# Decoder layer with causal attention, context mixing and a routed expert network

A Trainium2 kernel in raw Bass, and a series of changes to it. Each change is traced through the code, then its result is given.

The kernel runs one decoder layer over 16 tiles of 128 tokens, with a separate program for each engine and counted semaphores as the only order between them. A software pipeline of 24 steps carries the tiles through projection, attention, context mixing, two normalizations and the choice of an expert, in six groups of tiles. The eight PSUM banks are shared by purpose: scores in banks 0 to 3, turned probabilities in bank 4, output projection and routing in bank 5, attention values and small products in bank 6, and transposes in bank 7. Steps from 16 on move the small group products to banks 0, 1 and 3. After the loop, token rows are fetched by expert from DRAM in 23 slots, and the tensor, scalar and vector engines run the expert network on them.

## The inputs

The reference program's inputs, by name, type and shape:

~~~text
x: float32 [32, 64, 128]
ctx_1024: float32 [32, 64, 128]
L0_attn_wq_sem: float32 [128, 64]
L0_attn_wk_sem: float32 [128, 64]
L0_attn_wq_geo: float32 [128, 64]
L0_attn_wk_geo: float32 [128, 64]
L0_attn_wv: float32 [128, 128]
L0_attn_wo: float32 [128, 128]
L0_attn_k_sem_null: float32 [64]
L0_attn_k_geo_null: float32 [64]
L0_attn_v_null: float32 [128]
L0_xattn_Wq: float32 [128, 128]
L0_xattn_bq: float32 [128]
L0_xattn_Wk: float32 [128, 128]
L0_xattn_bk: float32 [128]
L0_xattn_Wv: float32 [128, 128]
L0_xattn_bv: float32 [128]
L0_xattn_Wo: float32 [128, 128]
L0_xattn_bo: float32 [128]
L0_ffn_W1: float32 [8, 128, 512]
L0_ffn_b1: float32 [8, 512]
L0_ffn_W2: float32 [8, 512, 128]
L0_ffn_b2: float32 [8, 128]
L0_ffn_Wr: float32 [128, 8]
L0_ffn_br: float32 [8]
~~~

## The kernel

This version passes the check below. Parts that the changes do not touch are left out, as marked.

~~~python
from contextlib import ExitStack
import numpy as np
import concourse.bass as bass
from concourse import mybir
ALU = mybir.AluOpType
ACT = mybir.ActivationFunctionType
AX = mybir.AxisListType
F32 = mybir.dt.float32
BF16 = mybir.dt.bfloat16
I32 = mybir.dt.int32
U32 = mybir.dt.uint32
P = 128
B, T, D = 32, 64, 128
H, HD = 16, 8
E, F = 8, 512
NT = B * T // P
BPT = P // T
EPS = 1e-5
STRIPS, HPS = 4, 4
FC = F // P
SLOTS = (NT * P + E * (P - 1)) // P
PAD_ROWS = NT + 1
REGION = PAD_ROWS * P
ROW = D + 2
NO_TOKEN = 1 << 20
WROW = F + FC
SCALE = 0.5
RING = 6
PAIR = 2 * (HD + 1)
KW = T + 1
EXT = D + E
UCOLS = E + 2 * BPT * 4
CHUNK = 3
CONSTS = [("ident", 128), ("cos8", 8), ("sin4", 4), ("strip_head", 4), ("causal", T),
# ... lines 35 to 41 left out
NCONST = _at
FIRST_CONSTS, SECOND_CONSTS = COL["center"][0], COL["tap_of"][0]
def routed_at(t):
    return max(t + 2, 5 + t // 2)
class Group:
    def __init__(self, n, first, size):
        self.n, self.first, self.size = n, first, size
        self.tiles, self.span = range(first, first + size), slice(first, first + size)
        self.ready = routed_at(first + size - 1)
        self.parts = (size + 1) // 2
        self.wide_before = 0
    def part(self, k):
        return slice(self.first + 2 * k, min(self.first + 2 * k + 2, self.first + self.size))
GROUPS = [Group(0, 0, 4), Group(1, 4, 4), Group(2, 8, 2), Group(3, 10, 2), Group(4, 12, 2), Group(5, 14, 2)]
for _g in GROUPS[1:]:
    _g.wide_before = GROUPS[_g.n - 1].wide_before + (GROUPS[_g.n - 1].parts > 1)
LAST = GROUPS[-1]
STEPS = LAST.ready + 7
def due(step, lag):
    return [g for g in GROUPS if g.ready + lag == step]
def routed_in(step):
    return [t for t in range(NT) if routed_at(t) == step]
class Tile:
    def __init__(self, c, i=None, U=1):
        self.c, self.i, self.U = c, i, U
        self.n = c if i is None else i * U + c
    def __add__(self, k):
        return Tile(self.c + k, self.i, self.U)
    def ring(self, size):
        return self.c % size
    def turn(self, size):
        return self.c // size if self.i is None else self.i * (self.U // size) + self.c // size
# ... lines 74 to 80 left out
def decoder_layer(nc, a, out):
    with ExitStack() as ctx:
        def sb(name, shape, dt=F32):
            return ctx.enter_context(nc.sbuf_tensor(name, shape, dt))
        def sem(name):
            return ctx.enter_context(nc.semaphore(name))
        rows_dram = nc.dram_tensor("token_rows", (E * REGION + P, ROW), F32, kind="Internal").ap()
        ps = ctx.enter_context(nc.psum_tensor("ps", [P, 8, 512], F32))
# ... lines 89 to 96 left out
        wr, br_bc = sb("wr", [P, E]), sb("br_bc", [P, E])
        w1, w2 = sb("w1", [P, RING, WROW]), sb("w2", [P, E * FC * D])
        b2_bc = sb("b2_bc", [P, E * D])
        x_all, ctxT = sb("x_all", [P, NT, D]), sb("ctxT", [P, B * T])
        pad_rows = sb("pad_rows", [P, PAD_ROWS, ROW])
        token_ids = sb("token_ids", [P, NT], I32)
        def const(name, parts=P):
            lo, hi = COL[name]
            return consts[0:parts, lo:hi]
        ident = const("ident")
        tri_b, ones_b = cb[:, 0:P], cb[:, P:2 * P]
        ident_b, causal_b = cb[:, 2 * P:3 * P], cb[:, 3 * P:3 * P + KW]
        region_b = cb[:, 3 * P + KW:3 * P + KW + 4 * E]
        vnull = sb("vnull", [P, H * (HD + 1)])
        wvoT, wqc, bvo_col = sb("wvoT", [P, P]), sb("wqc", [P, P]), sb("bvo_col", [P, 1])
        wvo, bvo = sb("wvo", [P, EXT]), sb("bvo", [P, EXT])
        sk_taps = sb("sk_taps", [P, B, 8])
        x_route, a_route = sb("x_route", [P, NT, UCOLS]), sb("a_route", [P, NT, UCOLS])
        mean_bias = sb("mean_bias", [P, NT, 8])
        routed = sb("routed", [P, NT, UCOLS])
        xT = sb("xT", [P, NT, P])
        roped, rope_b = sb("roped", [P, 4, 256]), sb("rope_b", [P, 4, 128])
        qkT, k4 = sb("qkT", [P, 2, 2 * P]), sb("k4", [P, 2, BPT, HPS, KW])
        v_blocks = sb("v_blocks", [P, 4, BPT * 8 * PAIR])
        row_max = sb("row_max", [P, 2, H])
        probs, null_e = sb("probs", [P, 2, H * T + H]), sb("null_e", [P, 2, H])
        probsT = sb("probsT", [P, 2, 8, P])
        null_v = sb("null_v", [P, 2, H * (HD + 1)])
        rden, attn, attnT = sb("rden", [P, 2, H]), sb("attn", [P, 2, P]), sb("attnT", [P, NT, P])
        y_all = sb("y_all", [P, NT, D])
        x1, y2 = sb("x1", [P, NT, D + UCOLS]), sb("y2", [P, NT, EXT])
        stats, mv = sb("stats", [P, NT, 6]), sb("mv", [P, NT, 2])
        square_sum = sb("square_sum", [P, NT])
        var_eps, rstd, shift = sb("var_eps", [P, 2, NT]), sb("rstd", [P, 2, NT]), sb("shift", [P, NT])
        sumT, skT = sb("sumT", [P, B]), sb("skT", [P, B])
        w_max, w_rec, w_sum = sb("w_max", [P, NT]), sb("w_rec", [P, NT]), sb("w_sum", [P, NT])
        w_tok, w_taps = sb("w_tok", [P, NT, 8]), sb("w_taps", [P, 4, 8, 8])
        w_perm, w_norm = sb("w_perm", [P, NT, 8]), sb("w_norm", [P, NT, 8])
        circ, cw = sb("circ", [P, NT, P]), sb("cw", [P, NT, EXT])
        rows = sb("rows", [P, NT, ROW])
        lg, lmax, lex = sb("lg", [P, NT, E]), sb("lmax", [P, NT]), sb("lex", [P, NT, E])
        lsum, eqr, first, onehot = sb("lsum", [P, NT]), sb("eqr", [P, NT, E]), sb("first", [P, NT]), sb("onehot", [P, NT, E], BF16)
        slot_f, slots = sb("slot_f", [P, NT, E]), sb("slots", [P, NT], U32)
        cnt, over, ntile = sb("cnt", [P, E]), sb("over", [P, E, 16]), sb("ntile", [P, E])
        tmp64, end_t = sb("tmp64", [P, E, E]), sb("end_t", [P, E])
        jump, jumps, row_f, row_at = sb("jump", [P, E]), sb("jumps", [P, SLOTS, E]), sb("row_f", [P, SLOTS]), sb("row_at", [P, SLOTS], I32)
        ge = sb("ge", [P, SLOTS, E])
        e_f, e_i = sb("e_f", [P, SLOTS]), sb("e_i", [P, SLOTS], I32)
        gelu_first = sb("gelu_first", [P, 1])
        g_rows = sb("g_rows", [P, RING, ROW])
        z_token = sb("z_token", [P, RING, 1], I32)
# ... lines 148 to 150 left out
        S = {name: sem(name) for name in """
# ... lines 152 to 158 left out
            cw_done cw_taken cw_ready ranks_in
            routed_done routed_ready agg_ready eps_ready rstd_ready shift_ready x1_ready scaled_ready
            mean_done m_max m_sub m_exp m_sum m_rec taps_ready perm_ready wnorm_ready circ_ready
            mix_a_done mix_b_done y2_a_ready y2_b_ready squared
            eps2_ready rstd2_ready x2_ready lg_ready lmax_ready ld_ready lex_ready
            lsum_ready gate_ready eqr_ready first_ready onehot_ready ranks_done counts_done ranks_taken
# ... lines 165 to 169 left out
        X_LOADS = [(0, 1), (1, 2), (2, 3), (3, 4), (4, 8), (8, 12), (12, 16)]
        x_in = [S[f"x_in{k}"] for k, (lo, hi) in enumerate(X_LOADS) for _ in range(lo, hi)]
        def count_first(eng, *values):
            values = [v if isinstance(v, int) else eng.to_reg(v) for v in values]
            eng.wait_ge(S["consts_in"], 16)
            return values if len(values) > 1 else values[0]
        class SlotValues:
            def __init__(self, eng, name, table, highest):
                self.eng, self.table, self.highest = eng, table, highest
                self.regs = [eng.alloc_register(f"{name}{r}") for r in range(RING)]
            def load(self, first, n=RING):
                regs = [self.regs[(first.c + k) % RING] for k in range(n)]
                self.eng.reg_load(regs, self.table[0:1, bass.ds(first.n, n)])
            def of(self, t):
                return nc.snap(self.regs[t.ring(RING)], min_val=0, max_val=self.highest)
# ... lines 185 to 187 left out
        w1_in = [S[f"w1_in{r}"] for r in range(RING)]
        strips_ps = ps[:, 0:STRIPS, 0:HPS * KW].rearrange("p s (h k) -> p s h k", k=KW)
        turned_ps = ps[:, 4, :]
        wo_ps, routed_ps = ps[:, 5, 256:384], ps[:, 5, 384:512]
        attn_ps, free6 = ps[:, 6, 0:H * (HD + 1)], ps[:, 6, 144:512]
        qkT_ps, v_ps, attnT_ps = ps[:, 7, 0:256], ps[:, 7, 256:384], ps[:, 7, 384:512]
        counts_ps = ps[:, 2, 0:E]
        def proj_ps(t):
            return ps[:, {1: 6, 2: 4}.get(t, 5), 0:256]
        def alone(step):
            return step >= NT
        def mean_ps(g):
            return ps[:, 0, 0:8 * g.size] if alone(g.ready + 1) else free6[:, 272:272 + 8 * g.size]
        def mix_ps(g, k):
            n = EXT * (g.part(k).stop - g.part(k).start)
            return ps[:, 1, 0:n] if alone(g.ready + 3) else free6[:, 0:n]
        def ranks_ps(g):
            return ps[:, 3, 0:E * g.size] if alone(g.ready + 6) else free6[:, 304:304 + E * g.size]
        block = ctx.enter_context(nc.Block())
        @block.sync
        def _(sp):
            def load_x(k):
                lo, hi = X_LOADS[k]
                sp.dma_start(xT[:, lo:hi, :], a["xT"][:, lo * P:hi * P].rearrange("d (t p) -> d t p", p=P)).then_inc(S[f"x_in{k}"], 16)
# ... lines 212 to 231 left out
            def fill_region(e):
                region = rows_dram[e * REGION:(e + 1) * REGION, :].rearrange("(p k) w -> p k w", k=PAD_ROWS)
                sp.dma_start(region, pad_rows[:, :, :]).then_inc(S["pads_in"], 16)
            sp.wait_ge(S["pads_made"], 2)
            sp.dma_start(rows_dram[E * REGION:, :], pad_rows[:, 0, :]).then_inc(S["pads_in"], 16)
            for e in range(E):
                fill_region(e)
            sp.dma_start(w2[:, :], a["w2"]).then_inc(S["ffn_in"], 16)
            sp.dma_start(b2_bc[:, :], a["b2"].partition_broadcast(P)).then_inc(S["ffn_in"], 16)
            slot_rows = SlotValues(sp, "row", row_at, E * REGION)
            slot_experts = SlotValues(sp, "w1_of", e_i, E - 1)
            def load_rows(t, static):
                r = t.ring(RING)
                if not static or t.c >= RING:
                    sp.wait_ge(S["token_taken"], t.n - (RING - 1))
                sp.dma_start(g_rows[:, r, :], rows_dram[bass.ds(slot_rows.of(t), P), :]).then_inc(gathered[r], 16)
            def load_w1(t, static):
                r = t.ring(RING)
                if not static or t.c >= RING:
                    sp.wait_ge(S["gel_ready"], (t.n - (RING - 1)) * 2)
                sp.dma_start(w1[:, r, :], a["w1"][bass.ds(slot_experts.of(t) * P, P), :]).then_inc(w1_in[r], 16)
# ... lines 253 to 277 left out
        def _(pool):
            def rope_add(t):
                pool.wait_ge(S["rope_b_done"], t + 1)
                r = t % 4
                ra = roped[:, r, :].rearrange("p (h c) -> p h c", c=HD)[:, :, 0:4]
                nc.gpsimd.tensor_tensor(ra, ra, rope_b[:, r, :].rearrange("p (h c) -> p h c", c=4), ALU.add).then_inc(S["rope_done"], 1)
# ... lines 284 to 297 left out
            def inverse_std(g):
                pool.wait_ge(S["eps_ready"], g.n + 1)
                nc.gpsimd.tensor_tensor(rstd[:, 0, g.span], var_eps[:, 0, g.span], const("minus_half")[:, g.span], ALU.pow).then_inc(S["rstd_ready"], 1)
            def scale_routed(g):
                pool.wait_ge(S["rstd_ready"], g.n + 1)
                pool.wait_ge(S["routed_ready"], g.ready - routed_at(0) + 1)
                nc.gpsimd.tensor_tensor(x1[:, g.span, D:], routed[:, g.span, :], rstd[:, 0, g.span].unsqueeze(2).to_broadcast([P, g.size, UCOLS]),
                                        ALU.mult).then_inc(S["scaled_ready"], 1)
            def second_inverse_std(g):
                pool.wait_ge(S["squared"], g.first + g.size)
                nc.gpsimd.tensor_scalar(var_eps[:, 1, g.span], square_sum[:, g.span], 1.0 / D, EPS, ALU.mult, ALU.add).then_inc(S["eps2_ready"], 1)
                pool.wait_ge(S["eps2_ready"], g.n + 1)
                nc.gpsimd.tensor_tensor(rstd[:, 1, g.span], var_eps[:, 1, g.span], const("minus_half")[:, g.span], ALU.pow).then_inc(S["rstd2_ready"], 1)
            def context_bias(c):
                pool.wait_ge(S["cw_taken"], c + 1)
                cw_c = cw[:, CHUNK * c:min(CHUNK * c + CHUNK, NT), :]
                nc.gpsimd.tensor_tensor(cw_c, cw_c, bvo[:, :].unsqueeze(1).to_broadcast(list(cw_c.shape)), ALU.add).then_inc(S["cw_ready"], 1)
# ... lines 315 to 390 left out
            def finish_tile(t, static):
                deviation(t + 1)
                store(t)
# ... lines 394 to 398 left out
        def _(pe):
            def project(t):
                pe.wait_ge(x_in[t], 16)
                if t >= 3:
                    pe.wait_ge(S["rope_b_done"], t)
                if t >= 7:
                    pe.wait_ge(S["wo_used"], t - 6)
                nc.tensor.matmul(proj_ps(t), xT[:, t, :], wqk[:, :], start=True, stop=True).then_inc(S["proj_done"], 1)
            def turn_qk(t):
                r = t % 4
                pe.wait_ge(S["rope_done"], t + 1)
                if t >= 1:
                    pe.wait_ge(S["v_ready"], t)
                if t >= 5:
                    pe.wait_ge(S["attnT_ready"], t - 4)
                nc.tensor.transpose(qkT_ps[:, 0:128], roped[:, r, 0:128], ident)
                nc.tensor.transpose(qkT_ps[:, 128:256], roped[:, r, 128:256], ident)
                for b in range(BPT):
                    for half in range(2):
                        heads = wv[:, :].rearrange("d (g two w) -> d two g w", two=2, w=HD)[:, half, :, :]
                        last = nc.tensor.matmul(v_ps[64 * half:64 * half + 64, b * T:(b + 1) * T], xT[:, t, b * T:(b + 1) * T],
                                                heads, start=True, stop=True)
                last.then_inc(S["v_done"], 1)
            def scores(t):
                r = t % 2
                if t >= 1:
                    pe.wait_ge(used[0], t)
                    pe.wait_ge(used[1], t)
                for s in range(STRIPS):
                    for b in range(BPT):
                        k = b if s < 2 else 1 - b
                        rows_k = slice(64 * k, 64 * k + 64)
                        nc.tensor.matmul(ps[b * T:(b + 1) * T, s, 0:HPS * KW], ident_b[rows_k, rows_k],
                                         causal_b[rows_k, :].unsqueeze(1).to_broadcast([T, HPS, KW]),
                                         start=True, stop=False, skip_group_check=True)
                pe.wait_ge(S["k4_ready"], t + 1)
                for s in range(STRIPS):
                    rows_s = slice(32 * s, 32 * s + 32)
                    for b in range(BPT):
                        last = nc.tensor.matmul(ps[b * T:(b + 1) * T, s, 0:HPS * KW], qkT[rows_s, r, b * T:(b + 1) * T],
                                                k4[rows_s, r, b, :, :].rearrange("p h k -> p (h k)"),
                                                start=False, stop=True, skip_group_check=True)
                last.then_inc(S["scored"], 1)
            def turn_probs(t, half):
                r = t % 2
                pe.wait_ge(used[half], t + 1)
                if t + half >= 1:
                    pe.wait_ge(S["probsT_ready"], t * 2 + half)
                for c in range(4 * half, 4 * half + 4):
                    last = nc.tensor.transpose(turned_ps[:, (c % 4) * P:(c % 4 + 1) * P], probs[:, r, c * P:(c + 1) * P], ident)
                last.then_inc(S["probsT_done"], 1)
            def mix_values(t):
# ... lines 451 to 453 left out
                for c in range(8):
                    for b in range(BPT):
                        at = PAIR * (8 * b + c)
                        last = nc.tensor.matmul(ps[b * T:(b + 1) * T, 6, PAIR * c:PAIR * (c + 1)], probsT[:, r, c, b * T:(b + 1) * T],
                                                v_blocks[:, t % 4, at:at + PAIR], start=True, stop=True)
                last.then_inc(S["attn_done"], 1)
            def turn_attn(t):
                pe.wait_ge(S["attn_ready"], t + 1)
                pe.wait_ge(S["v_ready"], min(t + 5, NT))
                if t >= 1:
                    pe.wait_ge(S["attnT_ready"], t)
                nc.tensor.transpose(attnT_ps, attn[:, t % 2, :], ident).then_inc(S["attnT_done"], 1)
            def project_out(t):
                pe.wait_ge(S["attnT_ready"], t + 1)
                if t >= 1:
                    pe.wait_ge(S["wo_used"], t)
                pe.wait_ge(S["rope_b_done"], min(t + 6, NT))
                nc.tensor.matmul(wo_ps, attnT[:, t, :], wo[:, :], start=True, stop=True).then_inc(S["wo_done"], 1)
# ... lines 472 to 485 left out
            def context_keys():
                pe.wait_ge(S["ctx_sums"], 4)
                pe.wait_ge(S["folds2_ready"], 2)
                nc.tensor.matmul(free6[:, 0:B], xattn_w[:, 1, :], sumT[:, :], start=True, stop=True).then_inc(S["sk_done"], 1)
            def route_of_x():
                pe.wait_ge(S["sk_taps_ready"], 1)
                nc.tensor.matmul(free6[:, 0:256], wqc[:, :], sk_taps[:, :, :].rearrange("p b c -> p (b c)"), start=True, stop=True).then_inc(S["x_route_done"], 1)
            def route_of_attn():
                pe.wait_ge(S["x_route_ready"], 1)
                nc.tensor.matmul(free6[:, 0:256], woT[:, :], x_route[:, :, E:], start=True, stop=True).then_inc(S["a_route_done"], 1)
            def query_bias():
                pe.wait_ge(S["bq_ready"], 1)
                pe.wait_ge(S["a_route_ready"], 1)
                for b in range(BPT):
                    last = nc.tensor.matmul(ps[b * T:(b + 1) * T, 6, 144:272], cols[:, 1:2].to_broadcast([P, T]),
                                            sk_taps[:, :, :].rearrange("p (t b) c -> p b t c", b=BPT)[:, b, :, :], start=True, stop=True)
                last.then_inc(S["bias_done"], 1)
            def context(c, t):
# ... lines 504 to 506 left out
                for k, i in enumerate(range(CHUNK * c, min(CHUNK * c + CHUNK, NT))):
                    last = nc.tensor.matmul(turned_ps[:, k * EXT:(k + 1) * EXT], ctxT[:, i * P:(i + 1) * P], wvo[:, :], start=True, stop=True)
                last.then_inc(S["cw_done"], 1)
            def route(tiles):
                pe.wait_ge(S["x_route_ready"], 1)
                pe.wait_ge(S["a_route_ready"], 1)
                for k, t in enumerate(tiles):
                    out_t = routed_ps[:, k * UCOLS:(k + 1) * UCOLS]
                    nc.tensor.matmul(out_t, attnT[:, t, :], a_route[:, t, :], start=True, stop=False)
                    last = nc.tensor.matmul(out_t, xT[:, t, :], x_route[:, t, :], start=False, stop=True)
                last.then_inc(S["routed_done"], 1)
            def means(g):
                if alone(g.ready + 1):
                    pe.wait_ge(S["m_sub"], g.n)
                pe.wait_ge(S["bias_ready"], 1)
                out_g = mean_ps(g)
                nc.tensor.matmul(out_g, ident, mean_bias[:, g.span, :].rearrange("p t c -> p (t c)"), start=True, stop=False, skip_group_check=True)
                pe.wait_ge(S["scaled_ready"], g.n + 1)
                for b in range(BPT):
# ... lines 526 to 529 left out
            def mix_context(g, k, done):
                if alone(g.ready + 3):
                    pe.wait_ge(S["y2_a_ready"], g.n)
                pe.wait_ge(S["cw_ready"], -(-(g.first + g.size) // CHUNK))
# ... lines 534 to 537 left out
            def ranks(g):
                if alone(g.ready + 6):
                    pe.wait_ge(S["ranks_taken"], g.n)
                pe.wait_ge(S["ranks_in"], 1)
# ... lines 542 to 554 left out
                last.then_inc(S["ranks_done"], 1)
                if g is LAST:
                    for t in g.tiles:
                        last = nc.tensor.matmul(counts_ps, ones_b, onehot[:, t, :], start=False, stop=(t == NT - 1))
                    last.then_inc(S["counts_done"], 1)
            def second_turn_read(t):
                for g in due(t, 1):
                    pe.wait_ge(S["m_sub"], g.n + 1)
                for g in due(t, 3):
                    pe.wait_ge(S["y2_a_ready"], g.n + 1)
            def first_turn_read(t):
                if 1 <= t < NT + 1:
                    pe.wait_ge(S["attn_ready"], t)
                for g in due(t, 4):
                    if g.parts > 1:
                        pe.wait_ge(S["y2_b_ready"], g.wide_before + 1)
                for g in due(t, 6):
                    pe.wait_ge(S["ranks_taken"], g.n + 1)
            pe.wait_ge(S["wqk_in"], 16)
            project(0)
            project(1)
            pe.wait_ge(S["consts_in"], 16)
            pe.wait_ge(S["wv_in"], 16)
            turn_qk(0)
            project(2)
            pe.wait_ge(S["mask_ready"], 1)
            pe.wait_ge(S["knull_ready"], 1)
            scores(0)
            turn_qk(1)
            project(3)
            turn_qk(2)
            for t in range(STEPS):
                if 2 <= t < NT + 2:
                    turn_attn(t - 2)
                if 2 <= t and CHUNK * (t - 2) < NT:
                    context(t - 2, t)
                if t + 1 < NT:
                    scores(t + 1)
                if t == 0:
                    pe.wait_ge(S["rope_b_done"], 3)
                if t <= NT:
                    second_turn_read(t - 1)
                    first_turn_read(t - 1)
                if t == 0:
                    weight_folds()
                if t == 1:
                    centered_folds()
                if t == 2:
                    context_keys()
                if t == 3:
                    route_of_x()
                if t == 4:
                    route_of_attn()
                if t == 5:
                    query_bias()
                if t == 6:
                    pe.wait_ge(S["bias_ready"], 1)
                for g in due(t, 6):
                    ranks(g)
                for g in due(t, 4):
                    if g.parts > 1:
                        mix_context(g, 1, "mix_b_done")
                if 1 <= t < NT + 1:
                    mix_values(t - 1)
                if t < NT:
                    if 2 <= t and CHUNK * (t - 2) < NT:
                        pe.wait_ge(S["cw_taken"], t - 1)
                    turn_probs(t, 0)
                if t + 3 < NT:
                    turn_qk(t + 3)
                if t < NT:
                    turn_probs(t, 1)
                if routed_in(t - 1):
                    pe.wait_ge(S["routed_ready"], t - routed_at(0))
                if 2 <= t < NT + 2:
                    project_out(t - 2)
                if routed_in(t):
                    route(routed_in(t))
                if t + 4 < NT:
                    project(t + 4)
                if not alone(t) and (due(t, 1) or due(t, 3)):
                    first_turn_read(t)
                for g in due(t, 1):
                    means(g)
                for g in due(t, 3):
                    mix_context(g, 0, "mix_a_done")
            def gxT_ps(r):
                return ps[:, 4 + r, 0:P]
            def y_ps(r):
                return ps[:, 6 + r, 0:D]
            def hT_ps(r, c):
                return ps[:, 2 * r + c // 2, (c % 2) * P:(c % 2 + 1) * P]
            def turn_rows(t):
                pe.wait_ge(gathered[t.ring(RING)], (t.turn(RING) + 1) * 16)
                nc.tensor.transpose(gxT_ps(t.ring(2)), g_rows[:, t.ring(RING), 0:D], ident).then_inc(S["gxT_done"], 1)
            def up(t):
                r, q = t.ring(2), t.ring(RING)
                pe.wait_ge(S["gxT_ready"], t.n + 1)
                pe.wait_ge(w1_in[q], (t.turn(RING) + 1) * 16)
                if t.i is not None or t.c >= 2:
                    pe.wait_ge(S["gel_ready"], (t.n - 1) * 2)
                for c in range(FC):
                    last = nc.tensor.matmul(hT_ps(r, c), w1[:, q, c * P:(c + 1) * P], gxT[:, r, :], start=True, stop=True)
                    if c % 2 == 1:
                        last.then_inc(S["up_done"], 1)
            def down(t, static):
                r = t.ring(2)
                e = experts.of(t)
                if not static or t.c >= 2:
                    pe.wait_ge(S["z_a"], t.n - 1)
                for c in range(FC):
                    if c % 2 == 0:
                        pe.wait_ge(S["gel_ready"], t.n * 2 + 1 + c // 2)
                    last = nc.tensor.matmul(y_ps(r), gelT[:, r, c * P:(c + 1) * P], w2[:, bass.ds(e * (FC * D) + c * D, D)],
                                            start=(c == 0), stop=(c == FC - 1))
                last.then_inc(S["down_done"], 1)
            pe.wait_ge(S["e_ready"], 1)
            pe.wait_ge(S["ffn_in"], 32)
            experts = SlotValues(pe, "w2_of", e_i, E - 1)
            experts.load(Tile(0), 2)
            pe.wait_ge(S["row_at_ready"], 1)
            for _ in range(3):
                nc.tensor.matmul(ps[:, 7, :], ident, w2[:, 0:512], start=True, stop=True)
            turn_rows(Tile(0))
            turn_rows(Tile(1))
            up(Tile(0))
            turn_rows(Tile(2))
            def expert_step(t, static):
                if not static or t.c + 1 < SLOTS:
                    up(t + 1)
                if not static or t.c + 3 < SLOTS:
                    turn_rows(t + 3)
                down(t, static)
            expert_step(Tile(0), True)
            expert_step(Tile(1), True)
            n0 = (SLOTS - 2 - 3) // RING
            with pe.Fori(0, n0) as i:
                experts.load(Tile(2, i, RING))
                for c in range(2, 2 + RING):
                    expert_step(Tile(c, i, RING), False)
            rest = 2 + RING * n0
# ... lines 696 to 699 left out
        def _(act):
            def copy(o, i):
                return nc.scalar.activation(o, i, ACT.Copy)
# ... lines 703 to 707 left out
            def take_probsT(t, half):
                act.wait_ge(S["probsT_done"], t * 2 + 1 + half)
                nc.scalar.activation(probsT[:, t % 2, 4 * half:4 * half + 4, :].rearrange("p a b -> p (a b)"), turned_ps,
                                     ACT.Exp, scale=SCALE).then_inc(S["probsT_ready"], 1)
            def take_attnT(t):
                act.wait_ge(S["attnT_done"], t + 1)
                copy(attnT[:, t, :], attnT_ps).then_inc(S["attnT_ready"], 1)
# ... lines 715 to 723 left out
            def null_weights(t):
                act.wait_ge(used[1], t + 1)
                if t >= 2:
                    act.wait_ge(S["null_v_ready"], t - 1)
                nc.scalar.activation(null_e[:, t % 2, :], probs[:, t % 2, H * T:H * T + H], ACT.Exp, scale=SCALE).then_inc(S["null_e_ready"], 1)
            def take_context(c):
                act.wait_ge(S["cw_done"], c + 1)
                tiles = slice(CHUNK * c, min(CHUNK * c + CHUNK, NT))
                n = EXT * (tiles.stop - tiles.start)
                copy(cw[:, tiles, :].rearrange("p a b -> p (a b)"), turned_ps[:, 0:n]).then_inc(S["cw_taken"], 1)
            def first_norm(g):
                act.wait_ge(S["shift_ready"], g.n + 1)
                for t in g.tiles:
                    nc.scalar.activation(x1[:, t, 0:D], y_all[:, t, :], ACT.Identity, scale=rstd[:, 0, t:t + 1],
                                         bias=shift[:, t:t + 1]).then_inc(S["x1_ready"], 1)
            def square_sums(g, k, ready, count):
                act.wait_ge(S[ready], count)
                for t in range(g.part(k).start, g.part(k).stop):
                    nc.scalar.activation(rows[:, t, 0:D], y2[:, t, 0:D], ACT.Square, accum_out=square_sum[:, t:t + 1]).then_inc(S["squared"], 1)
            def second_norm(g):
                act.wait_ge(S["rstd2_ready"], g.n + 1)
                for t in g.tiles:
                    nc.scalar.activation(rows[:, t, 0:D], y2[:, t, 0:D], ACT.Identity, scale=rstd[:, 1, t:t + 1]).then_inc(S["x2_ready"], 1)
            def exp_means(g):
                act.wait_ge(S["m_sub"], g.n + 1)
                nc.scalar.activation(w_tok[:, g.span, :], w_tok[:, g.span, :], ACT.Exp).then_inc(S["m_exp"], 1)
            def exp_logits(g):
                act.wait_ge(S["ld_ready"], g.n + 1)
                nc.scalar.activation(lex[:, g.span, :], lg[:, g.span, :], ACT.Exp).then_inc(S["lex_ready"], 1)
            act.wait_ge(S["blocks_zero"], 1)
            take_qv(0)
            take_qv(1)
            null_weights(0)
            take_qv(2)
            for t in range(STEPS):
                if 2 <= t < NT + 2:
                    take_attnT(t - 2)
# ... lines 761 to 783 left out
            def take_rows(t):
                act.wait_ge(S["gxT_done"], t.n + 1)
                copy(gxT[:, t.ring(2), :], ps[:, 4 + t.ring(2), 0:P]).then_inc(S["gxT_ready"], 1)
            def gelu(t):
                r, q = t.ring(2), t.ring(RING)
                for c in range(FC):
                    if c % 2 == 0:
                        act.wait_ge(S["up_done"], t.n * 2 + 1 + c // 2)
                    last = nc.scalar.activation(gelT[:, r, c * P:(c + 1) * P], ps[:, 2 * r + c // 2, (c % 2) * P:(c % 2 + 1) * P],
                                                ACT.Gelu, bias=w1[:, q, F + c:F + c + 1])
                    if c % 2 == 1:
# ... lines 795 to 799 left out
            def expert_step(t, static):
                if not static or t.c + 1 < SLOTS:
                    gelu(t + 1)
                if not static or t.c + 3 < SLOTS:
                    take_rows(t + 3)
            run_steps(act, expert_step, SLOTS, RING, 3)
        @block.vector
        def _(dve):
            v = nc.vector
            route_step = [0]
            def chained(ins, name="route"):
                route_step[0] += 1
                ins.then_inc(S["route"], 1)
                dve.wait_ge(S["route"], route_step[0])
# ... lines 814 to 850 left out
            def residual(t):
                dve.wait_ge(S["wo_done"], t + 1)
                dve.wait_ge(S["proj_done"], min(t + 7, NT))
                v.tensor_tensor(y_all[:, t, :], wo_ps, x_all[:, t, :], ALU.add).then_inc(S["wo_used"], 1)
                dve.wait_ge(S["wo_used"], t + 1)
                v.bn_stats(stats[:, t, :], y_all[:, t, :]).then_inc(S["stats_ready"], 1)
# ... lines 857 to 864 left out
            rope(0)
            v.tensor_copy(ident_b, ident)
            v.memset(causal_b[:, T:KW], 0.0)
            v.tensor_copy(causal_b[:, 0:T], const("causal")).then_inc(S["mask_ready"], 1)
# ... lines 869 to 891 left out
            def context_sums(c):
                span = slice(c * B // 4, (c + 1) * B // 4)
                dve.wait_ge(S["ctxT_in"], 16)
                v.tensor_reduce(sumT[:, span], ctxT[:, :].rearrange("p (b k) -> p b k", k=T)[:, span, :], AX.X, ALU.add).then_inc(S["ctx_sums"], 1)
            def context_keys():
                v.tensor_scalar(cols[:, 1:3], cols[:, 1:3], float(T), None, ALU.mult).then_inc(S["bq_ready"], 1)
                dve.wait_ge(S["bq_ready"], 1)
                dve.wait_ge(S["sk_done"], 1)
                v.tensor_scalar(skT[:, :], free6[:, 0:B], cols[:, 2:3], 1.0 / (H * T), ALU.add, ALU.mult).then_inc(S["sk_ready"], 1)
                dve.wait_ge(S["sk_ready"], 1)
                v.tensor_tensor(sk_taps[:, :, :], skT[:, :].unsqueeze(2).to_broadcast([P, B, 8]),
                                const("chan8").unsqueeze(1).to_broadcast([P, B, 8]), ALU.mult).then_inc(S["sk_taps_ready"], 1)
            def route_of_x():
                dve.wait_ge(S["x_route_done"], 1)
                v.tensor_copy(x_route[:, :, E:], free6[:, 0:256].rearrange("p (t c) -> p t c", c=16)).then_inc(S["x_route_ready"], 1)
            def route_of_attn():
                dve.wait_ge(S["a_route_done"], 1)
                v.tensor_copy(a_route[:, :, E:], free6[:, 0:256].rearrange("p (t c) -> p t c", c=16)).then_inc(S["a_route_ready"], 1)
            def query_bias():
                dve.wait_ge(S["bias_done"], 1)
                v.tensor_copy(mean_bias[:, :, :], free6[:, 0:128].rearrange("p (t c) -> p t c", c=8)).then_inc(S["bias_ready"], 1)
            def take_routed(t):
                tiles = routed_in(t)
                v.tensor_copy(routed[:, tiles[0]:tiles[-1] + 1, :], routed_ps[:, 0:UCOLS * len(tiles)].rearrange("p (t c) -> p t c", c=UCOLS)).then_inc(S["routed_ready"], 1)
            def variance(g):
                dve.wait_ge(S["stats_ready"], g.first + g.size)
                for t in g.tiles:
                    v.bn_aggr(mv[:, t, :], stats[:, t, :]).then_inc(S["agg_ready"], 1)
                dve.wait_ge(S["agg_ready"], g.first + g.size)
                v.tensor_scalar(var_eps[:, 0, g.span], mv[:, g.span, 1], EPS, None, ALU.add).then_inc(S["eps_ready"], 1)
            def shifts(g):
                dve.wait_ge(S["rstd_ready"], g.n + 1)
                v.scalar_tensor_tensor(shift[:, g.span], mv[:, g.span, 0], -1.0, rstd[:, 0, g.span], ALU.mult, ALU.mult).then_inc(S["shift_ready"], 1)
            def subtract_mean_max(g):
                dve.wait_ge(S["mean_done"], g.n + 1)
                mean = mean_ps(g).rearrange("p (t c) -> p t c", c=8)
                v.tensor_reduce(w_max[:, g.span], mean, AX.X, ALU.max).then_inc(S["m_max"], 1)
                dve.wait_ge(S["m_max"], g.n + 1)
                v.tensor_tensor(w_tok[:, g.span, :], mean, w_max[:, g.span].unsqueeze(2).to_broadcast([P, g.size, 8]),
                                ALU.subtract).then_inc(S["m_sub"], 1)
            def weight_sums(g):
                dve.wait_ge(S["m_exp"], g.n + 1)
# ... lines 934 to 936 left out
            def permute(g):
                dve.wait_ge(S["taps_ready"], g.n + 1)
                v.tensor_reduce(w_perm[:, g.span, :], w_taps[:, 0:g.size, :, :], AX.X, ALU.add).then_inc(S["perm_ready"], 1)
            def second_sum(g, k, done, count, ready):
# ... lines 941 to 943 left out
                tiles = g.part(k)
                v.tensor_tensor(y2[:, tiles, :], mix_ps(g, k).rearrange("p (t d) -> p t d", d=EXT), x1[:, tiles, 0:EXT],
                                ALU.add).then_inc(S[ready], 1)
            def choose(g):
# ... lines 948 to 950 left out
                for t in g.tiles:
                    v.scalar_tensor_tensor(lg[:, t, :], y2[:, t, D:EXT], rstd[:, 1, t:t + 1], br_bc[:, :], ALU.mult, ALU.add).then_inc(S["lg_ready"], 1)
                dve.wait_ge(S["lg_ready"], g.first + g.size)
                v.tensor_reduce(top, lg_g, AX.X, ALU.max).then_inc(S["lmax_ready"], 1)
# ... lines 955 to 962 left out
            def gates(g):
                dve.wait_ge(S["lex_ready"], g.n + 1)
                v.tensor_reduce(lsum[:, g.span], lex[:, g.span, :], AX.X, ALU.add).then_inc(S["lsum_ready"], 1)
                dve.wait_ge(S["lsum_ready"], g.n + 1)
                v.reciprocal(rows[:, g.span, D:D + 1].squeeze(2), lsum[:, g.span]).then_inc(S["gate_ready"], 1)
            def place(g):
                dve.wait_ge(S["ranks_done"], g.n + 1)
# ... lines 970 to 985 left out
            for t in range(STEPS):
                if t + 3 < NT:
                    rope(t + 3)
                if not alone(t - 1):
                    second_turn_written(t - 1)
                for g in due(t, 2):
# ... lines 992 to 1000 left out
                if t + 1 < NT:
                    subtract_max(t + 1)
                if not alone(t):
                    first_turn_written(t)
                if 1 <= t < NT + 1:
# ... lines 1006 to 1010 left out
                if t == 2:
                    context_keys()
                if t == 3:
                    route_of_x()
                if t == 4:
                    route_of_attn()
                if t == 5:
                    query_bias()
                for g in due(t, 6):
                    place(g)
                for g in due(t, 4):
                    if g.parts > 1:
                        second_sum(g, 1, "mix_b_done", g.wide_before + 1, "y2_b_ready")
                for g in due(t, 2):
                    weight_sums(g)
                    permute(g)
                if t == 2:
                    dve.wait_ge(S["x_all_in"], 16)
                if routed_in(t):
                    dve.wait_ge(S["routed_done"], t - routed_at(0) + 1)
                if 2 <= t < NT + 2:
                    residual(t - 2)
                if routed_in(t):
                    take_routed(t)
                for g in due(t, 0):
                    variance(g)
                for g in due(t, 1):
                    shifts(g)
                for g in due(t, 6):
                    gates(g)
                if t == 5:
                    dve.wait_ge(S["router_in"], 16)
                for g in due(t, 5):
                    choose(g)
                if t < 2:
                    context_sums(2 * t)
                    context_sums(2 * t + 1)
            dve.wait_ge(S["counts_done"], 1)
# ... lines 1049 to 1066 left out
            def combine(t, static):
                e = experts.of(t)
                r, q = t.ring(2), t.ring(RING)
                if not static or t.c >= RING:
                    dve.wait_ge(stored[q], t.turn(RING) * 16)
                if not static or t.c >= 2:
                    dve.wait_ge(S["z_ready"], t.n - 1)
                dve.wait_ge(S["down_done"], t.n + 1)
                v.tensor_tensor(z[:, r, :], ps[:, 6 + r, 0:D], b2_bc[:, bass.ds(e * D, D)], ALU.add).then_inc(S["z_a"], 1)
                dve.wait_ge(S["z_a"], t.n + 1)
                dve.wait_ge(gathered[q], (t.turn(RING) + 1) * 16)
                v.scalar_tensor_tensor(z[:, r, :], z[:, r, :], g_rows[:, q, D:D + 1], g_rows[:, q, 0:D], ALU.mult, ALU.add).then_inc(S["row_used"], 1)
                v.tensor_copy(z_token[:, q, :], g_rows[:, q, D + 1:D + 2].bitcast(I32)).then_inc(S["token_taken"], 1)
            def finish(t):
                r, q = t.ring(2), t.ring(RING)
                dve.wait_ge(S["z_rs"], t.n + 1)
                v.tensor_scalar(z_out[:, q, :], z[:, r, :], z_mv[:, r, 0:1], z_rstd[:, r, 1:2], ALU.subtract, ALU.mult).then_inc(S["z_ready"], 1)
            def z_statistics(t, static):
# ... lines 1085 to 1087 left out
                v.bn_stats(z_stats[:, r, :], z[:, r, :]).then_inc(S["z_st"], 1)
                if not static or t.c >= 1:
                    finish(t + -1)
                turn = count_first(dve, t.n + 1)
# ... lines 1092 to 1099 left out
            def expert_step(t, static):
                combine(t, static)
                z_statistics(t, static)
# ... lines 1103 to 1114 left out
def shape_constants():
    c = {}
    p = np.arange(P)
    c["ident"] = np.eye(P)
    ang = (p % T).astype(np.float32)[:, None] * (1.0 / 10000.0 ** (np.arange(0, 4, 2, dtype=np.float32) / 4)).astype(np.float32)[None]
    cos, sin = np.cos(ang), np.sin(ang)
# ... lines 1121 to 1140 left out
def kernel(**inputs):
# ... lines 1142 to 1145 left out
    L = "L0_attn_"
    def headed(geo, sem):
        return np.concatenate([geo.reshape(-1, H, 4), sem.reshape(-1, H, 4)], 2).reshape(-1, P)
    f32, ids = shape_constants()
    A = "L0_xattn_"
    M = "L0_ffn_"
# ... lines 1152 to 1166 left out
    aps = {k: nc.dram_tensor("in_" + k, v.shape, mybir.dt.from_np(v.dtype), kind="ExternalInput").ap() for k, v in arrays.items()}
    out = nc.dram_tensor("out_0", (B * T, D), F32, kind="ExternalOutput").ap()
# ... lines 1169 to 1172 left out
~~~

## The check

Each version is built for the chip and then run in the instruction-level simulator with its race detector on. The run must end, and the outputs must be finite and agree with the reference within bounds. A version can fail by a data race (a PSUM bank conflict among them), a semaphore race, a deadlock, NaN or inf, wrong values, a read of memory that it has not written, or a refusal by the build. The simulator fills memory that was never written with NaN and refuses most reads of bytes that still belong to an earlier tile.

## Change 1, to the kernel above

~~~diff
--- before.py
+++ after.py
@@ -570,6 +570,9 @@
                         pe.wait_ge(S["y2_b_ready"], g.wide_before + 1)
                 for g in due(t, 6):
                     pe.wait_ge(S["ranks_taken"], g.n + 1)
+            def warm(n):
+                for _ in range(n):
+                    nc.tensor.matmul(turned_ps[:, 0:128], ident, ident, start=True, stop=True)
             pe.wait_ge(S["wqk_in"], 16)
             project(0)
             project(1)
@@ -673,8 +676,7 @@
             experts = SlotValues(pe, "w2_of", e_i, E - 1)
             experts.load(Tile(0), 2)
             pe.wait_ge(S["row_at_ready"], 1)
-            for _ in range(3):
-                nc.tensor.matmul(ps[:, 7, :], ident, w2[:, 0:512], start=True, stop=True)
+            warm(20)
             turn_rows(Tile(0))
             turn_rows(Tile(1))
             up(Tile(0))
~~~

The change adds a helper `warm(n)` and replaces three matmuls into bank 7, which read `w2`, with twenty matmuls of `ident` into `turned_ps[:, 0:128]` ahead of `turn_rows(Tile(0))`. Two things are to be checked: whether every read of bank 4 by `take_probsT` and `take_context` is finished before `warm(20)` writes it, and whether `down` still runs only after `w2` has landed under `ffn_in`.

`turn_probs(15, 1)` is the loop's last write to bank 4, and it waits for `probsT_ready` of `t * 2 + half`, which is 31. The 32nd read is the activation of `take_probsT(15, 1)`, which reads `turned_ps` and writes half of `probsT` in one instruction. `mix_values(15)` reads that half at step 16, and the kernel as given orders it after that write. `context` runs at steps 2 to 7, each followed by a wait for `cw_taken` of `t - 1`, so all 6 `take_context` reads are over by step 7. `warm(20)` comes later on the same queue. `turn_rows(Tile(0))` then overwrites the same columns, and `take_rows` reads only behind `gxT_done`.

The loads of `w2` and `b2_bc` each add 16 to `ffn_in`. `pe.wait_ge(S["ffn_in"], 32)` stays ahead of `warm(20)` and of every `down`. The Trainium skill's page "DMA: Bandwidth & Descriptors" says that only the full count means all data has landed, and 32 is the full count of both loads. The removed matmuls raised no semaphore, and `down` opens its bank 7 sum with `start=(c == 0)`.

Verdict: it passes the check.

Result: the version passed the check.

## Change 2, on top of change 1

~~~diff
--- before.py
+++ after.py
@@ -676,7 +676,8 @@
             experts = SlotValues(pe, "w2_of", e_i, E - 1)
             experts.load(Tile(0), 2)
             pe.wait_ge(S["row_at_ready"], 1)
-            warm(20)
+            for _ in range(3):
+                nc.tensor.matmul(ps[:, 7, :], ident, w2[:, 0:512], start=True, stop=True)
             turn_rows(Tile(0))
             turn_rows(Tile(1))
             up(Tile(0))
~~~

The change puts back three matmuls of `ident` by `w2[:, 0:512]` into bank 7 in place of `warm(20)`, leaving `warm` defined but not called. Two things are to be checked: whether all readers of `attnT_ps`, `v_ps` and `qkT_ps` in bank 7 are done before these matmuls write it, and whether the `ffn_in` wait covers their read of `w2`.

`turn_qk(15)`, at step 12, is the last write to `qkT_ps` and `v_ps`. From `turn_attn(11)`, at step 13, each `turn_attn` waits for `v_ready` of `min(t + 5, NT)`, which is 16, and then writes `attnT_ps` in the same bank 7. The kernel as given therefore already has all reads of `qkT_ps` and `v_ps` over before those writes. The last reader left is `take_attnT(15)`, and `project_out(15)` waits at step 17 for `attnT_ready` of 16. No later step writes bank 7, so the three matmuls find it without a reader. `down(Tile(1))` overwrites columns 0 to 127 of their output with `start=(c == 0)`, and `combine` reads only those columns of the bank, behind `down_done`.

The loads of `w2` and `b2_bc` each put 16 on `ffn_in`, and `pe.wait_ge(S["ffn_in"], 32)` stands a few lines ahead of the matmuls. A sum of 32 can be reached only when both loads have given their full 16, so `w2[:, 0:512]` has landed. Its 512 fp32 columns fill exactly one bank. Bank 4, which `warm(20)` wrote, is next written by `turn_rows(Tile(0))`, and nothing read the products of `warm`.

Verdict: it passes the check.

Result: the version passed the check.

## Change 3, on top of change 1

~~~diff
--- before.py
+++ after.py
@@ -587,6 +587,8 @@
             project(3)
             turn_qk(2)
             for t in range(STEPS):
+                if t > NT:
+                    warm(6)
                 if 2 <= t < NT + 2:
                     turn_attn(t - 2)
                 if 2 <= t and CHUNK * (t - 2) < NT:
~~~

The change calls `warm(6)` at the top of each step after `NT`, so six matmuls of `ident` write `turned_ps[:, 0:128]` before the step's other work. Two things are to be checked: whether the tensor engine has waited for the last `take_probsT` read of bank 4 before the first `warm(6)`, and whether no value in bank 4 is still needed in the steps after `NT`.

`if t > NT:` is first true at step 17. At step 15 `turn_probs(15, 1)` waits for `probsT_ready` of 31, which settles every `take_probsT` read but the last. That last one is a single activation that reads `turned_ps` and writes the upper half of `probsT`. `mix_values(15)` runs at step 16, because `1 <= t < NT + 1`, and reads all eight chunks of `probsT`. The kernel as given orders those reads after the write, so the bank 4 read is over before step 17 begins. The `take_context` reads were covered by `cw_taken` of 6 at step 7.

`scores`, `turn_probs`, `turn_qk`, `project` and `context` are all guarded off beyond step 16. What remains uses other banks: `turn_attn` bank 7, `project_out` and `route` bank 5, `mean_ps` bank 0, `mix_ps` bank 1, `counts_ps` bank 2 and `ranks_ps` bank 3. Each matmul of `warm` has `start=True`, which clears written-bits only in its own bank, so no open sum elsewhere is disturbed. The next reader of bank 4 is `take_rows`, behind the `gxT_done` that `turn_rows` raises after overwriting the same 128 columns.

Verdict: it passes the check.

Result: the version passed the check.

## Change 4, on top of change 2

~~~diff
--- before.py
+++ after.py
@@ -126,7 +126,7 @@
         y_all = sb("y_all", [P, NT, D])
         x1, y2 = sb("x1", [P, NT, D + UCOLS]), sb("y2", [P, NT, EXT])
         stats, mv = sb("stats", [P, NT, 6]), sb("mv", [P, NT, 2])
-        square_sum = sb("square_sum", [P, NT])
+        squares, square_sum = sb("squares", [P, D]), sb("square_sum", [P, NT])
         var_eps, rstd, shift = sb("var_eps", [P, 2, NT]), sb("rstd", [P, 2, NT]), sb("shift", [P, NT])
         sumT, skT = sb("sumT", [P, B]), sb("skT", [P, B])
         w_max, w_rec, w_sum = sb("w_max", [P, NT]), sb("w_rec", [P, NT]), sb("w_sum", [P, NT])
@@ -595,7 +595,7 @@
                     scores(t + 1)
                 if t == 0:
                     pe.wait_ge(S["rope_b_done"], 3)
-                if t <= NT:
+                if not alone(t):
                     second_turn_read(t - 1)
                     first_turn_read(t - 1)
                 if t == 0:
@@ -627,8 +627,6 @@
                     turn_qk(t + 3)
                 if t < NT:
                     turn_probs(t, 1)
-                if routed_in(t - 1):
-                    pe.wait_ge(S["routed_ready"], t - routed_at(0))
                 if 2 <= t < NT + 2:
                     project_out(t - 2)
                 if routed_in(t):
@@ -742,7 +740,7 @@
             def square_sums(g, k, ready, count):
                 act.wait_ge(S[ready], count)
                 for t in range(g.part(k).start, g.part(k).stop):
-                    nc.scalar.activation(rows[:, t, 0:D], y2[:, t, 0:D], ACT.Square, accum_out=square_sum[:, t:t + 1]).then_inc(S["squared"], 1)
+                    nc.scalar.activation(squares[:, :], y2[:, t, 0:D], ACT.Square, accum_out=square_sum[:, t:t + 1]).then_inc(S["squared"], 1)
             def second_norm(g):
                 act.wait_ge(S["rstd2_ready"], g.n + 1)
                 for t in g.tiles:
@@ -915,6 +913,7 @@
                 v.tensor_copy(mean_bias[:, :, :], free6[:, 0:128].rearrange("p (t c) -> p t c", c=8)).then_inc(S["bias_ready"], 1)
             def take_routed(t):
                 tiles = routed_in(t)
+                dve.wait_ge(S["routed_done"], t - routed_at(0) + 1)
                 v.tensor_copy(routed[:, tiles[0]:tiles[-1] + 1, :], routed_ps[:, 0:UCOLS * len(tiles)].rearrange("p (t c) -> p t c", c=UCOLS)).then_inc(S["routed_ready"], 1)
             def variance(g):
                 dve.wait_ge(S["stats_ready"], g.first + g.size)
@@ -1029,8 +1028,6 @@
                     permute(g)
                 if t == 2:
                     dve.wait_ge(S["x_all_in"], 16)
-                if routed_in(t):
-                    dve.wait_ge(S["routed_done"], t - routed_at(0) + 1)
                 if 2 <= t < NT + 2:
                     residual(t - 2)
                 if routed_in(t):
~~~

The change sends `square_sums` output to a new `squares`, skips the turn reads at step `NT`, drops the `routed_ready` wait and moves the `routed_done` wait after `residual`. Two things are to be checked: whether `project_out` and `route` stay apart from `residual` and `take_routed` in bank 5 through the last steps, and whether `mix_values(15)` writes bank 6 only after `place` has read `ranks_ps`.

`residual(t - 2)` waits for `proj_done` of `min(t + 5, NT)`, already met by `project(15)` at step 11. From step 12 only the moved `routed_done` wait kept it behind `route`, so `route([10])` can now write bank 5 while `residual(10)` reads `wo_ps`. At step 16 `mix_values(15)` loses the `ranks_taken` wait of `first_turn_read(15)`, so `place` for `GROUPS[1]` may still be reading bank 6. Both places are broken.

A third fault comes sooner. For `GROUPS[0]`, `part(0)` holds tiles 0 and 1, and `square_sums` issues two activations that both write all of `squares[:, :]`. Its only wait, `act.wait_ge(S[ready], count)`, stands before the loop. The Trainium skill's page "ScalarE: Activation LUTs" says back-to-back ACTIVATEs overlap, so the second write is unordered against the first.

`choose(GROUPS[0])`, at vector step 11, uses `rstd[:, 1, t:t + 1]`, which `second_inverse_std` makes after `squared` reaches 4. These activations therefore precede step 12. Nothing reads `squares`, so this race alone harms no value on a chip; the bank collisions would.

Verdict: it fails with a data race.

Result: the version failed with a data race.

~~~text
RaceCondition: Single-core race (core 0)
WRITE(squares) without proper synchronization with prior op WRITE(squares) which is Activation instruction #100, but this WRITE is only synchronized with Activation instructions through #94.
Prior Instruction I-2988 : ACT Activation wait:S[y2_a_ready]>=1 out=[dt.float32@squares_set:[[128, 128], [1, 128]], dt.float32@square_sum_set:[[16, 128], [1, 1]]] in=[dt.float32@y2_set:[[2176, 128], [1, 128]], 0, 1, 0] func=ActivationFunctionType.Square  update:S[squared]++1
Current Instruction I-2989 : ACT Activation out=[dt.float32@squares_set:[[128, 128], [1, 128]], dt.float32@square_sum_set+1:[[16, 128], [1, 1]]] in=[dt.float32@y2_set+136:[[2176, 128], [1, 128]], 0, 1, 0] func=ActivationFunctionType.Square  update:S[squared]++1
~~~

## Change 5, on top of change 2

~~~diff
--- before.py
+++ after.py
@@ -587,6 +587,8 @@
             project(3)
             turn_qk(2)
             for t in range(STEPS):
+                if t > NT:
+                    warm(6)
                 if 2 <= t < NT + 2:
                     turn_attn(t - 2)
                 if 2 <= t and CHUNK * (t - 2) < NT:
~~~

The change calls the so far unused `warm(6)` at the start of every step beyond `NT`, writing `turned_ps[:, 0:128]` with products of `ident`. Two things are to be checked: whether nothing written to bank 4 before or during these steps is read after `warm(6)` overwrites it, and whether an earlier `probsT_ready` wait orders the final `take_probsT` read before the first `warm(6)`.

`turn_probs(15, 1)` at step 15 makes the loop's last products that anyone reads from bank 4, and the only reader of them is `take_probsT(15, 1)`. `context` wrote the bank at steps 2 to 7, and `cw_taken` of 6 at step 7 closed those reads. From step 17 to step 23 the remaining tensor work writes bank 7 (`turn_attn`), bank 5 (`project_out`, `route`) and banks 0, 1, 2 and 3 (`mean_ps`, `mix_ps`, `counts_ps`, `ranks_ps`). After the loop `turn_rows(Tile(0))` overwrites columns 0 to 127 of bank 4 before it raises `gxT_done` for `take_rows`. No product of `warm(6)` replaces a value still needed.

The printed `probsT_ready` wait in `turn_probs(15, 1)` asks for 31, one short of the final 32. The remaining activation reads `turned_ps` and writes chunks 4 to 7 of `probsT` in one instruction. `mix_values(15)` reads those chunks at step 16, and the kernel as given orders that read after the write. The tensor engine therefore stands behind the final `take_probsT` read before step 17 issues its first `warm(6)`.

Verdict: it passes the check.

Result: the version passed the check.
